# A change to a kernel

A Trainium2 kernel in Tile for eight cores. Each change is traced through the code before it is run; then its result is given, and at the end why.

## The reference

~~~python
import numpy as np
import jax
import jax.numpy as jnp
def _softmax(x, axis=-1):
    return jax.nn.softmax(x, axis=axis)
def _gelu(x):
    return jax.nn.gelu(x, approximate=True)
def _silu(x):
    return jax.nn.silu(x)
def _sigmoid(x):
    return jax.nn.sigmoid(x)
def _layernorm(x, axis=-1, eps=1e-05):
    m = jnp.mean(x, axis=axis, keepdims=True)
    v = jnp.var(x, axis=axis, keepdims=True)
    return (x - m) / jnp.sqrt(v + eps)
def _scatter_add(tgt, idx, src, axis=0):
    return tgt.at[idx].add(src)
def _segment_sum(src, seg, n):
    return jax.ops.segment_sum(src, seg, n)
kernel_name = 'mk_adj_resnorm_d1_adj_r2_368dfd'
def setup_float32(seed: int=0):
    np.random.seed(seed)
    _w = jnp.asarray
    def _rec_inputs():
        import jax
        import jax.numpy as jnp
        _gk = jax.random.key(0)
        x = -0.0005963 + 1.001 * jax.random.normal(jax.random.fold_in(_gk, 1), (2048, 256), jnp.float32)
        _a = jax.random.bernoulli(jax.random.fold_in(_gk, 2), 0.0078125, (2048, 2048))
        _a = jnp.logical_or(_a, jnp.swapaxes(_a, -1, -2))
        _a = jnp.logical_or(_a, jnp.eye(2048, dtype=bool))
        _af = _a.astype(jnp.float32)
        adj = _af
        return (x, adj)
    x, adj = _rec_inputs()
    def _L0_gnn_setup():
        import jax, jax.numpy as jnp
        import numpy as np
        N = 3072
        D_IN = 256
        D_OUT = 256
        DENSITY = 0.005
        key = jax.random.key(0)
        ks = jax.random.split(key, 12)
        x = jax.random.normal(ks[0], (N, D_IN), dtype=jnp.float32)
        adj_a = (jax.random.uniform(ks[1], (N, N)) < DENSITY).astype(jnp.float32)
        adj_b = (jax.random.uniform(ks[2], (N, N)) < DENSITY).astype(jnp.float32)
        W_sa = jax.random.normal(ks[3], (D_IN, D_OUT), dtype=jnp.float32) * (1.414 / np.sqrt(D_IN + D_OUT))
        a_sa = jax.random.normal(ks[4], (1, 2 * D_OUT), dtype=jnp.float32) * (1.414 / np.sqrt(1 + 2 * D_OUT))
        stdv = 1.0 / np.sqrt(D_OUT)
        W_gcnb = jax.random.uniform(ks[5], (D_IN, D_OUT), minval=-stdv, maxval=stdv, dtype=jnp.float32)
        b_gcnb = jax.random.uniform(ks[6], (D_OUT,), minval=-stdv, maxval=stdv, dtype=jnp.float32)
        s = 1.0 / np.sqrt(2 * D_IN)
        Wa = jax.random.uniform(ks[7], (1, 2 * D_IN), minval=-s, maxval=s, dtype=jnp.float32)
        ba = jax.random.uniform(ks[8], (1,), minval=-s, maxval=s, dtype=jnp.float32)
        Wb = jax.random.uniform(ks[9], (1, 2 * D_IN), minval=-s, maxval=s, dtype=jnp.float32)
        bb = jax.random.uniform(ks[10], (1,), minval=-s, maxval=s, dtype=jnp.float32)
        return {'x': x, 'adj_a': adj_a, 'adj_b': adj_b, 'W_sa': W_sa, 'a_sa': a_sa, 'W_gcnb': W_gcnb, 'b_gcnb': b_gcnb, 'Wa': Wa, 'ba': ba, 'Wb': Wb, 'bb': bb}
    _L0_gnn_all = _L0_gnn_setup()
    _L0_gnn_in = {k: v for k, v in _L0_gnn_all.items() if k in ('W_sa', 'a_sa', 'W_gcnb', 'b_gcnb', 'Wa', 'ba', 'Wb', 'bb')}
    del _L0_gnn_all
    return {'x': x, 'adj': adj, 'L0_gnn_W_sa': _L0_gnn_in['W_sa'], 'L0_gnn_a_sa': _L0_gnn_in['a_sa'], 'L0_gnn_W_gcnb': _L0_gnn_in['W_gcnb'], 'L0_gnn_b_gcnb': _L0_gnn_in['b_gcnb'], 'L0_gnn_Wa': _L0_gnn_in['Wa'], 'L0_gnn_ba': _L0_gnn_in['ba'], 'L0_gnn_Wb': _L0_gnn_in['Wb'], 'L0_gnn_bb': _L0_gnn_in['bb']}
def reference_float32(x, adj, L0_gnn_W_sa, L0_gnn_a_sa, L0_gnn_W_gcnb, L0_gnn_b_gcnb, L0_gnn_Wa, L0_gnn_ba, L0_gnn_Wb, L0_gnn_bb):
    import jax
    import jax.numpy as jnp
    def _L0_gnn_ref(x, adj_a, adj_b, W_sa, a_sa, W_gcnb, b_gcnb, Wa, ba, Wb, bb):
        import jax, jax.numpy as jnp
        import numpy as np
        N = 3072
        D_IN = 256
        D_OUT = 256
        DENSITY = 0.005
        type_sum_a = adj_a @ x
        type_sum_b = adj_b @ x
        attn_a = jax.nn.sigmoid(jnp.concatenate([type_sum_a, x], axis=1) @ Wa.T + ba)
        attn_b = jax.nn.sigmoid(jnp.concatenate([type_sum_b, x], axis=1) @ Wb.T + bb)
        h = x @ W_sa
        Hd = h.shape[1]
        s_left = h @ a_sa[0, :Hd]
        s_right = h @ a_sa[0, Hd:]
        scores = s_left[:, None] + s_right[None, :]
        e = jnp.where(adj_a != 0, jnp.exp(-jax.nn.leaky_relu(scores, 0.01)), 0.0)
        attn = e / (jnp.sum(e, axis=1, keepdims=True) + 1e-05)
        x_a = attn @ h
        x_b = adj_b @ (x @ W_gcnb) + b_gcnb
        return jax.nn.sigmoid(attn_a * x_a + attn_b * x_b)
    x = _layernorm(x + _L0_gnn_ref(x, adj, adj, L0_gnn_W_sa, L0_gnn_a_sa, L0_gnn_W_gcnb, L0_gnn_b_gcnb, L0_gnn_Wa, L0_gnn_ba, L0_gnn_Wb, L0_gnn_bb), axis=-1)
    return x
_drawn_inputs = setup_float32
def setup_float32(seed=0):
    import zlib
    import numpy as np
    out = dict(_drawn_inputs(seed))
    spreads = {}
    factors = {'L0_gnn_a_sa': 5.401, 'L0_gnn_b_gcnb': 8.0, 'L0_gnn_Wa': 4.394}
    for name, (base, spread) in spreads.items():
        noise = np.random.default_rng([zlib.crc32(name.encode()), seed]).standard_normal(out[name].shape)
        drawn = base * np.exp(spread * noise) if base else spread * noise
        out[name] = jnp.asarray(drawn.astype(out[name].dtype))
    for name, factor in factors.items():
        out[name] = (out[name] * factor).astype(out[name].dtype)
    return out
def setup_inputs():
    return {k: jnp.asarray(v).astype(jnp.bfloat16) for k, v in setup_float32(0).items()}
def reference(**inputs):
    out = reference_float32(**{k: v.astype(jnp.float32) for k, v in inputs.items()})
    return jax.tree.map(lambda v: v.astype(jnp.bfloat16), out)
~~~

## The kernel

This version passes the check below.

~~~python
import math
import concourse.bass as bass
import concourse.tile as tile
from concourse import mybir
from concourse.libnrt import ArmIdentity
from concourse.masks import make_identity
from concourse.replica_groups import get_dma_mask_from_physical, logical_to_physical_core_id
BF = mybir.dt.bfloat16
F32 = mybir.dt.float32
ACT = mybir.ActivationFunctionType
ALU = mybir.AluOpType
AX = mybir.AxisListType
P = 128
N = 2048
D = 256
R = 256
NT = N // P
NODE = 128
NWARM = 10
def input_shard_spec():
    return {"adj": (("core_a", "core_b", "hbm"), None)}
def kernel(tc, ins, outs):
    nc = tc.nc
    x, adj = ins["x"], ins["adj"]
    W_sa, a_sa = ins["L0_gnn_W_sa"], ins["L0_gnn_a_sa"]
    W_g, b_g = ins["L0_gnn_W_gcnb"], ins["L0_gnn_b_gcnb"]
    Wa, ba, Wb, bb = (ins["L0_gnn_" + k] for k in ("Wa", "ba", "Wb", "bb"))
    out = outs[0]
    PE, V, S, G = nc.tensor, nc.vector, nc.scalar, nc.gpsimd
    def mm(o, l, r, start=False, stop=False):
        PE.matmul(o, lhsT=l, rhs=r, start=start, stop=stop, skip_group_check=True)
    with (
        tc.sbuf_pool(name="sb", bufs=1) as sb,
        tc.psum_pool(name="ps", bufs=1) as ps,
        tc.manual_schedule(),
    ):
        wsa = sb.tile([P, 2, D], BF, name="wsa")
        acol = sb.tile([P, 4], BF, name="acol")
        arow = sb.tile([1, 2 * D], BF, name="arow")
        xown = sb.tile([P, 2, D], BF, name="xown")
        x_sb = sb.tile([P, NT, D], BF, name="x_sb")
        adj_sb = sb.tile([P, 2, N], BF, name="adj_sb")
        wgx = sb.tile([P, 2, D + 2], BF, name="wgx")
        brow = sb.tile([P, 2], BF, name="brow")
        bbc = sb.tile([P, D], BF, name="bbc")
        vb = sb.tile([P, 2, D], F32, name="vb")
        half = sb.tile([P, 1], F32, name="half")
        wc = sb.tile([P, 2, 4], BF, name="wc")
        wcol = sb.tile([P, 2, 4], BF, name="wcol")
        slp = sb.tile([P, 2, 2], BF, name="slp")
        ident = sb.tile([P, P], BF, name="ident")
        ones = sb.tile([P, R], BF, name="ones")
        mhalf = sb.tile([P, 2], F32, name="mhalf")
        lneps = sb.tile([P, 1], F32, name="lneps")
        every = [sb.tile([P, 7, D], BF, name=f"every{t}") for t in range(2)]
        mine = [sb.tile([P, D], BF, name=f"mine{t}") for t in range(2)]
        st = sb.tile([P, 2, 9], F32, name="st")
        junk = sb.tile([P, 1], F32, name="junk")
        sro = sb.tile([P, 2], F32, name="sro")
        srg = sb.tile([P, 8, 2], F32, name="srg")
        dhg = [sb.tile([P, 8, D + 2], BF, name=f"dhg{t}") for t in range(2)]
        def load_x(eng, lo, hi):
            eng.dma_start(out=x_sb[:, lo:hi, :], in_=x[P * lo : P * hi, :].rearrange("(t p) d -> p t d", p=P))
        def load_adj(eng, q):
            eng.dma_start(
                out=adj_sb[:, :, 512 * q : 512 * q + 512],
                in_=adj[:, 512 * q : 512 * q + 512].rearrange("(t p) j -> p t j", t=2),
            )
        nc.sync.dma_start(out=wsa[:], in_=W_sa.rearrange("(c p) d -> p c d", p=P))
        load_adj(nc.sync, 0)
        nc.sync.dma_start(out=arow[:], in_=a_sa[:, :])
        pid = S.partition_id()
        S.dma_start(out=xown[:], in_=x[bass.ds(pid * R, R), :].rearrange("(t p) d -> p t d", t=2))
        load_x(nc.sync, 0, 4)
        load_adj(nc.sync, 1)
        load_adj(nc.sync, 2)
        load_x(nc.sync, 4, 8)
        load_x(nc.sync, 8, 12)
        V.memset(ones[:], 1.0)
        V.memset(brow[:], 0.0)
        make_identity(nc, ident[:])
        G.memset(mhalf[:], -0.5)
        G.memset(half[:], 0.5)
        G.memset(lneps[:], math.log(1e-5))
        S.activation(junk[:], lneps[:], ACT.Exp)
        for t in range(2):
            V.memset(every[t][:], 0.0)
        V.memset(st[:, :, 6:8], 0.0)
        V.memset(st[:, :, 8:9], 4e-5 * D)
        pm = ps.tile([P, 512], F32, name="pm")
        psl = ps.tile([P, 512], F32, name="psl")
        pT = ps.tile([P, 2, R], F32, name="pT")
        pz = [ps.tile([P, 512], F32, name=f"pz{t}") for t in range(2)]
        def tr_tile(dt, name):
            return ps.tile([P, 1024 if dt == BF else 512], dt, name=name, tag="tr", bufs=3)
        adjT = sb.tile([P, NT, R], BF, name="adjT")
        e1 = sb.tile([P, NT, R], BF, name="e1")
        dm = sb.tile([P, NT, R], BF, name="dm")
        e2 = sb.tile([P, NT, R], BF, name="e2")
        down = sb.tile([P, 2], F32, name="down")
        dho = [sb.tile([P, D + 2], BF, name=f"dho{t}") for t in range(2)]
        xTo = sb.tile([P, 2, R], BF, name="xTo")
        eps = sb.tile([P, 2], F32, name="eps")
        wsaT = sb.tile([P, 2, D], BF, name="wsaT")
        Tb = sb.tile([P, 2, R], BF, name="Tb")
        gate = sb.tile([P, 2, 4], F32, name="gate")
        v1 = sb.tile([P, 2, D], F32, name="v1")
        rs = sb.tile([P, 2], F32, name="rs")
        x2 = sb.tile([P, 2, D], BF, name="x2")
        mv = sb.tile([P, 2, 2], F32, name="mv")
        rstd = sb.tile([P, 2], F32, name="rstd")
        z = [sb.tile([P, D], F32, name=f"z{t}") for t in range(2)]
        th = [sb.tile([P, D], BF, name=f"th{t}") for t in range(2)]
        y = [sb.tile([P, D], BF, name=f"y{t}") for t in range(2)]
        pas = {}
        def warm(n):
            for _ in range(n):
                mm(pz[1][:, 0:R], ones[:, 0:P], ones[:], start=True, stop=True)
        def nsr(j):
            return srg[:, j // 2, j % 2 : j % 2 + 1]
        def adj_transposes(q, lo=0, hi=4, into=None):
            dst = tr_tile(BF, f"pa{q}")[:] if into is None else into
            for u in range(lo, hi):
                pas[4 * q + u] = dst
                j = 4 * q + u
                for t in range(2):
                    PE.transpose(
                        dst[:, u * R + t * P : u * R + t * P + P], adj_sb[:, t, j * P : j * P + P], ident[:]
                    )
        def adj_evac(q, copy, lo=0, hi=4):
            copy(adjT[:, 4 * q + lo : 4 * q + hi, :].rearrange("p t i -> p (t i)"), pas[4 * q + lo][:, R * lo : R * hi])
        def t_mms(q, lo=0, hi=4):
            for j in range(4 * q + lo, 4 * q + hi):
                for c in range(2):
                    mm(pT[:, c, :], x_sb[:, j, c * P : c * P + P], adjT[:, j, :],
                       start=j == 0 and c == 0, stop=j == NT - 1)
        def p_mms(t, par, qs=range(4)):
            for j in (4 * q + 2 * u + par for q in qs for u in range(2)):
                mm(pz[t][:, 0 : D + 1], e2[:, j, t * P : t * P + P], dhg[par][:, j // 2, 0 : D + 1],
                   start=j == 0, stop=j == NT - 1)
        def exps(par, qs):
            for j in (4 * q + 2 * u + par for q in qs for u in range(2)):
                S.activation(e1[:, j, :], psl[:, 0:R], ACT.Exp, bias=nsr(j))
        def masks(q):
            js = slice(4 * q, 4 * q + 4)
            V.tensor_scalar(dm[:, js, :], adjT[:, js, :], 0.0, None, op0=ALU.not_equal)
        def mins(par, q):
            w = (slice(None), slice(4 * q + par, 4 * q + 4, 2), slice(None))
            V.tensor_tensor(e2[w], e1[w], dm[w], op=ALU.min)
        def own_rows(t):
            S.activation(dho[t][:, 0:D], pz[1][:, t * D : t * D + D], ACT.Copy, scale=down[:, t : t + 1])
            G.tensor_copy(dho[t][:, D : D + 2], down[:, t : t + 1].to_broadcast([P, 2]))
        def spread(t):
            return cc.remote_dma_broadcast_einops(
                dhg[t][:], dho[t][:], remote_sem=cc.sems[1 + t], repeat="R p f -> S p R f"
            )
        with tc.collective(replica_groups=[list(range(8))], shared_outs=[srg[:], dhg[0][:], dhg[1][:]], sems=3) as cc:
            for o, src in enumerate((ba, bb)):
                G.dma_start(out=brow[0:1, o : o + 1], in_=src.rearrange("(o d) -> o d", o=1))
            warm(NWARM)
            ptw = tr_tile(BF, "ptw")
            for dc in range(2):
                for kc in range(2):
                    PE.transpose(
                        ptw[:, dc * D + kc * P : dc * D + kc * P + P], wsa[:, kc, dc * P : dc * P + P], ident[:]
                    )
            V.tensor_copy(wsaT[:].rearrange("p a b -> p (a b)"), ptw[:, 0:512])
            adj_transposes(0, 0, 2)
            pac = pm[:, 8:12]
            for c in range(4):
                mm(pac[:, c : c + 1], arow[:, P * c : P * c + P], ones[0:1, 0:1], start=c == 0, stop=True)
            V.tensor_copy(acol[:], pac)
            adj_evac(0, S.copy, 0, 2)
            pxo = [tr_tile(BF, "pxo"), pz[0][:].bitcast(BF)]
            for kc in range(2):
                for t in range(2):
                    PE.transpose(pxo[kc][:, t * P : t * P + P], xown[:, t, kc * P : kc * P + P], ident[:])
            pw = pm[:, 16:20].rearrange("p (k s) -> p k s", k=2)
            for kc in range(2):
                for dc in range(2):
                    mm(pw[:, kc, :], wsaT[:, dc, kc * P : kc * P + P],
                       acol[:].rearrange("p (s c) -> p c s", s=2)[:, dc, :],
                       start=kc == 0 and dc == 0, stop=dc == 1)
            V.tensor_copy(xTo[:, 0, :], pxo[0][:, 0:R])
            V.tensor_scalar(wcol[:, :, 0:2], pw, -0.99, None, op0=ALU.mult)
            V.tensor_copy(xTo[:, 1, :], pxo[1][:, 0:R])
            V.scalar_tensor_tensor(
                wcol[:, :, 2:4], in0=pw, scalar=-0.99, in1=wcol[:, :, 0:2], op0=ALU.mult, op1=ALU.subtract
            )
            adj_transposes(0, 2, 4, into=tr_tile(BF, "pa0b")[:])
            adj_evac(0, S.copy, 2, 4)
            t_mms(0, 0, 1)
            psc = pm[:, 32:36].rearrange("p (t s) -> p t s", t=2)
            for t in range(2):
                for k, (kc, v) in enumerate(((0, 0), (1, 0), (0, 2), (1, 2))):
                    mm(psc[:, t, :], xTo[:, kc, t * P : t * P + P], wcol[:, kc, v : v + 2],
                       start=t == 0 and k == 0, stop=k == 3)
            V.tensor_copy(sro[:], psc[:, :, 1])
            V.memset(adj_sb[:, 0, 1536:1537], 0.0)
            t_mms(0, 1, 2)
            inc = cc.remote_dma_broadcast_einops(srg[:], sro[:], remote_sem=cc.sems[0], repeat="R p f -> S p R f")
            load_adj(nc.sync, 3)
            load_x(nc.sync, 12, 16)
            with nc.allow_non_contiguous_dma(reason="small columns"):
                for g, w in enumerate((Wa, Wb)):
                    nc.sync.dma_start(out=wc[:, g, :], in_=w.rearrange("o (c p) -> p (o c)", p=P))
            nc.sync.dma_start(out=wgx[:, :, 0:D], in_=W_g.rearrange("(c p) d -> p c d", p=P))
            nc.sync.dma_start(out=bbc[:], in_=b_g.rearrange("(o d) -> o d", o=1).to_broadcast([P, D]))
            V.tensor_copy(slp[:, :, 0], psc[:, :, 0])
            V.tensor_tensor(slp[:, :, 1], psc[:, :, 0], slp[:, :, 0], op=ALU.subtract)
            S.activation(down[:], psc[:, :, 1], ACT.Exp, scale=0.01 / 0.99)
            for t in range(2):
                for kc in range(2):
                    mm(pz[1][:, t * D : t * D + D], xTo[:, kc, t * P : t * P + P], wsa[:, kc, :],
                       start=t == 0 and kc == 0, stop=kc == 1)
            own_rows(0)
            incs = [inc, spread(0)]
            adj_transposes(1)
            adj_evac(1, V.tensor_copy)
            for t in range(2):
                for v in range(2):
                    mm(psl[:, t * P : t * P + P], slp[:, t, v : v + 1].to_broadcast([P, P]), ident[:],
                       start=t == 0 and v == 0, stop=v == 1)
            S.activation(eps[:], psc[:, :, 0], ACT.Exp, bias=lneps[:], scale=-0.01 / 0.99)
            own_rows(1)
            incs.append(spread(1))
            for sem, n, buf in zip(cc.sems, incs, (srg, dhg[0], dhg[1])):
                cc.wait_inc(sem, n, acquire=[buf[:]])
        with tc.collective(replica_groups=[list(range(8))], shared_outs=[every[0][:], every[1][:]], sems=4) as cc:
            adj_transposes(2)
            adj_evac(2, V.tensor_copy)
            t_mms(0, 2, 4)
            exps(0, range(4))
            t_mms(1)
            adj_transposes(3)
            t_mms(2)
            G.tensor_copy(wgx[:, :, D : D + 2], wc[:, :, 0:2].rearrange("p g c -> p c g"))
            masks(0)
            masks(1)
            mins(0, 0)
            mins(0, 1)
            masks(2)
            adj_evac(3, V.tensor_copy)
            t_mms(3)
            mins(0, 2)
            masks(3)
            mins(0, 3)
            exps(1, range(4))
            for q in range(4):
                mins(1, q)
                if q == 2:
                    V.tensor_copy(Tb[:].rearrange("p a b -> p (a b)"), pT[:].rearrange("p a b -> p (a b)"))
            V.tensor_scalar(x2[:], xown[:], 2.0, None, op0=ALU.mult)
            pv = [tr_tile(F32, f"pv{t}") for t in range(2)]
            def value_mms(t):
                ts = slice(t * P, t * P + P)
                mm(pv[t][:, D : D + 2], ones[:, 0:P], brow[:], start=True)
                for c in range(2):
                    mm(pv[t][:, D : D + 2], xTo[:, c, ts], wc[:, :, 2 + c])
                for c in range(2):
                    mm(pv[t][:, 0 : D + 2], Tb[:, c, ts], wgx[:, c, :], stop=c == 1)
            def gates(t):
                S.activation(gate[:, t, 0:2], pv[t][:, D : D + 2], ACT.Tanh, scale=0.5)
            def value_bias(t):
                V.tensor_tensor(vb[:, t, :], pv[t][:, 0:D], bbc[:], op=ALU.add)
            def value_gate(t):
                S.activation(gate[:, t, 0:2], gate[:, t, 0:2], ACT.Identity, bias=half[:], scale=0.5)
            def value_scale(t):
                S.activation(v1[:, t, :], vb[:, t, :], ACT.Copy, scale=gate[:, t, 1:2])
            p_mms(0, 0)
            value_mms(0)
            value_mms(1)
            p_mms(0, 1)
            p_mms(1, 0)
            p_mms(1, 1)
            def rs_add(t):
                V.tensor_add(rs[:, t : t + 1], pz[t][:, D : D + 1], eps[:, t : t + 1])
            def rs_inv(t):
                V.reciprocal(rs[:, t : t + 1], rs[:, t : t + 1])
            def rs_gate(t):
                V.tensor_mul(rs[:, t : t + 1], rs[:, t : t + 1], gate[:, t, 0:1])
            def gated(t):
                V.scalar_tensor_tensor(
                    z[t][:], in0=pz[t][:, 0:D], scalar=rs[:, t : t + 1], in1=v1[:, t, :], op0=ALU.mult, op1=ALU.add
                )
                S.activation(th[t][:], z[t][:], ACT.Tanh, scale=0.5)
            def norm_y(t):
                V.tensor_tensor(y[t][:], th[t][:], x2[:, t, :], op=ALU.add)
            def norm_rstd(t):
                V.bn_aggr(mv[:, t, :], st[:, t, :])
                if t == 0:
                    G.tensor_tensor(rstd[:, 0:1], mv[:, 0, 1:2], mhalf[:, 0:1], op=ALU.pow)
                else:
                    S.activation(rstd[:, 1:2], mv[:, 1, 1:2], ACT.Abs_reciprocal_sqrt)
            def norm_out(t):
                V.tensor_scalar(
                    mine[t][:], y[t][:], mv[:, t, 0:1], rstd[:, t : t + 1], op0=ALU.subtract, op1=ALU.mult
                )
            def send(t):
                for arm in tc.SwitchCoreId([mybir.EngineType.Pool], n=NODE):
                    rank = arm.logical % 8
                    base = arm.logical - rank
                    if rank == 0:
                        if t == 0:
                            cc.wait_entry_barrier(synchronizes=[every[0][:], every[1][:]])
                        incs = 0
                        for r in range(1, 8):
                            m = get_dma_mask_from_physical(logical_to_physical_core_id(base + r), arm.pa.phys)
                            incs += m.bit_count()
                        cc.wait_inc(cc.sems[t], incs, acquire=[every[t][:]])
                    else:
                        dst = ArmIdentity(logical_to_physical_core_id(base), n=NODE)
                        m = get_dma_mask_from_physical(arm.pa.phys, dst.pa.phys)
                        cc.remote_dma(
                            every[t][:, rank - 1, :], mine[t][:], remote_sem=cc.sems[t], local_sem=cc.sems[2 + t],
                            pid=dst.pa.pnc, routing_id=dst.pa.rid, dma_engine_mask=m,
                        )
            def sends_done():
                for arm in tc.SwitchCoreId([mybir.EngineType.Pool], n=NODE):
                    rank = arm.logical % 8
                    if rank:
                        dst = logical_to_physical_core_id(arm.logical - rank)
                        m = get_dma_mask_from_physical(arm.pa.phys, dst)
                        for t in range(2):
                            cc.wait_inc(cc.sems[2 + t], m.bit_count(), acquire_for_writing=[mine[t][:]])
            for t in range(2):
                gates(t)
                value_gate(t)
                value_bias(t)
                value_scale(t)
            rs_add(0)
            rs_inv(0)
            rs_gate(0)
            gated(0)
            norm_y(0)
            V.bn_stats(st[:, 0, 0:6], y[0][:])
            norm_rstd(0)
            norm_out(0)
            send(0)
            rs_add(1)
            rs_inv(1)
            rs_gate(1)
            gated(1)
            norm_y(1)
            V.bn_stats(st[:, 1, 0:6], y[1][:])
            norm_rstd(1)
            norm_out(1)
            send(1)
            sent = G.memset(junk[:], 0.0)
            sends_done()
        oview = out.rearrange("(r t p) d -> t p r d", t=2, p=P)
        for t in range(2):
            nc.sync.dma_start(out=oview[t, :, 0, :], in_=mine[t][:])
        stores = [nc.sync.dma_start(out=oview[t, :, 1:8, :], in_=every[t][:]) for t in range(2)]
        tc.add_manual_dep(stores[0].ins, sent.ins.name,
            mybir.DependencyInfo(mybir.DependencyClass.Sync, mybir.DependencyReason.DATA), reason="sends first")
~~~

## The check

Each version is built for the chip and then run in the instruction-level simulator with its race detector on. The run must end, and the outputs must be finite and agree with the reference within bounds. A version can fail by a data race, a semaphore race, a deadlock, NaN or inf, wrong values, a read of memory that it has not written, or a refusal by the build. The simulator fills memory that was never written with NaN and refuses most reads of bytes that still belong to an earlier tile. Tile gives a tile its slot at its first write; tiles of one tag take their slots in the order in which the code first writes them, while other ready work may be reordered; a deadlock over slots is found when the kernel is built. The race detector takes semaphore waits and drains, with what follows from them, as order. Queue order serves between TensorE's matmuls and transposes, except in the row-tile case below; on another engine it does not order a compute instruction's write after an earlier compute instruction's read, whatever the distance. It also counts as data races, when nothing orders them, two engines on one PSUM bank and 32-partition quadrant, reads included; two matmuls from different row tiles of one tiling mode into one bank and quadrant; and two Pool instructions in which different Q7 cores both read or both write the same 16 partitions, the cores being counted from each operand's start partition. A wait on an engine's compute instruction covers its earlier compute instructions. Most reads of SBUF or PSUM bytes last written under another tensor's name are refused, padding included.

## Change 1, to the kernel above

~~~diff
--- before.py
+++ after.py
@@ -106,6 +106,7 @@
         gate = sb.tile([P, 2, 4], F32, name="gate")
         v1 = sb.tile([P, 2, D], F32, name="v1")
         rs = sb.tile([P, 2], F32, name="rs")
+        iga = sb.tile([P, 2], F32, name="iga")
         x2 = sb.tile([P, 2, D], BF, name="x2")
         mv = sb.tile([P, 2, 2], F32, name="mv")
         rstd = sb.tile([P, 2], F32, name="rstd")
@@ -241,14 +242,15 @@
             mins(0, 1)
             masks(2)
             adj_evac(3, V.tensor_copy)
+            mins(0, 2)
+            p_mms(0, 0, (0,))
             t_mms(3)
-            mins(0, 2)
             masks(3)
             mins(0, 3)
             exps(1, range(4))
             for q in range(4):
                 mins(1, q)
-                if q == 2:
+                if q == 0:
                     V.tensor_copy(Tb[:].rearrange("p a b -> p (a b)"), pT[:].rearrange("p a b -> p (a b)"))
             V.tensor_scalar(x2[:], xown[:], 2.0, None, op0=ALU.mult)
             pv = [tr_tile(F32, f"pv{t}") for t in range(2)]
@@ -267,18 +269,18 @@
                 S.activation(gate[:, t, 0:2], gate[:, t, 0:2], ACT.Identity, bias=half[:], scale=0.5)
             def value_scale(t):
                 S.activation(v1[:, t, :], vb[:, t, :], ACT.Copy, scale=gate[:, t, 1:2])
-            p_mms(0, 0)
+            p_mms(0, 0, range(1, 4))
             value_mms(0)
             value_mms(1)
             p_mms(0, 1)
             p_mms(1, 0)
             p_mms(1, 1)
-            def rs_add(t):
-                V.tensor_add(rs[:, t : t + 1], pz[t][:, D : D + 1], eps[:, t : t + 1])
-            def rs_inv(t):
+            def row_scale(t):
+                V.scalar_tensor_tensor(
+                    rs[:, t : t + 1], in0=pz[t][:, D : D + 1], scalar=eps[:, t : t + 1], in1=iga[:, t : t + 1],
+                    op0=ALU.add, op1=ALU.mult,
+                )
                 V.reciprocal(rs[:, t : t + 1], rs[:, t : t + 1])
-            def rs_gate(t):
-                V.tensor_mul(rs[:, t : t + 1], rs[:, t : t + 1], gate[:, t, 0:1])
             def gated(t):
                 V.scalar_tensor_tensor(
                     z[t][:], in0=pz[t][:, 0:D], scalar=rs[:, t : t + 1], in1=v1[:, t, :], op0=ALU.mult, op1=ALU.add
@@ -327,20 +329,19 @@
                 gates(t)
                 value_gate(t)
                 value_bias(t)
+            for t in range(2):
+                V.tensor_scalar(iga[:, t : t + 1], gate[:, t, 0:1], 1e-20, None, op0=ALU.max)
+                V.reciprocal(iga[:, t : t + 1], iga[:, t : t + 1])
                 value_scale(t)
-            rs_add(0)
-            rs_inv(0)
-            rs_gate(0)
+            row_scale(0)
             gated(0)
             norm_y(0)
             V.bn_stats(st[:, 0, 0:6], y[0][:])
             norm_rstd(0)
+            row_scale(1)
+            gated(1)
             norm_out(0)
             send(0)
-            rs_add(1)
-            rs_inv(1)
-            rs_gate(1)
-            gated(1)
             norm_y(1)
             V.bn_stats(st[:, 1, 0:6], y[1][:])
             norm_rstd(1)
~~~

### Trace

1. Hunks in the diff's order.
 - (a) adds `iga`, SBUF F32 `[P, 2]`, untagged pool `sb`.
 - (b) moves `mins(0, 2)` above `t_mms(3)` in the text, and puts `p_mms(0, 0, (0,))` on PE before `t_mms(3)`; this touches `pz[0]`, `e2`, `dhg[0]`.
 - (c) moves the `Tb` copy from `q == 2` to `q == 0`; this touches `pT`, `Tb`.
 - (d) cuts the later call to `p_mms(0, 0, range(1, 4))`.
 - (e) replaces `rs_add`, `rs_inv`, `rs_gate` by `row_scale`, which reads `pz[t]`, `eps`, `iga` and writes `rs`.
 - (f) adds a max and a reciprocal on V into `iga`, and moves `value_scale` to a second loop.
 - (g) moves row scaling and `gated(1)` ahead of `norm_out(0)` and `send(0)`.

2. Hunk (a). Who writes `iga` before it is read? `V.tensor_scalar(iga[:, t : t + 1], gate[:, t, 0:1], 1e-20, None, op0=ALU.max)` writes both columns, for t=0 and t=1, before `row_scale(0)`. The in-place reciprocal follows under the same name. The growth is 8 bytes per partition plus padding. The large tiles (`x_sb`, `adj_sb`, `adjT`, `e1`, `dm`, `e2` at 8192 bytes each, `dhg` near 8 KiB, `every` at 7 KiB) leave the total far below the limit.

3. Hunk (b), the accumulation. With qs=(0,), `j in (4 * q + 2 * u + par ...)` gives j=0 and j=2. At j=0 `start` is true, and bank `pz[0]` has its bits cleared. The later `range(1, 4)` gives 4, 6, 8, 10, 12, 14, all with start false; `p_mms(0, 1)` then gives 1, 3, ..., 15, with stop at 15. So the sixteen terms each occur once, with one start, issued first.
 Does anything disturb the bits in between? `t_mms(3)` runs between the halves and writes `pT`, which is `[P, 2, 256]` F32, exactly 2 KiB, its own bank. The Trainium skill's page on PSUM limits a clear to the bank and quadrants written, so `pz[0]` keeps its bits. `value_mms` starts in `pv[t]`, tiles of tag `tr`, again other banks: `pm`, `psl`, `pT`, two `pz` and three `tr` make eight.

4. Hunk (b), earlier content of `pz[0]`. The first collective used it as `pxo[1]`, read by `V.tensor_copy(xTo[:, 1, :], pxo[1][:, 0:R])`. Could the earlier matmul overwrite it too soon? The view comes from the same tile `pz[0]`, so Tile records that V read and makes the start matmul wait for it. Moreover `xTo` is consumed by matmuls in the first collective, earlier on PE. The old `pz[0]` data are dead.

5. Hunk (b), operands. `e2[:, j, t * P : ...]` for j=0, 2 comes from `mins(0, 0)`, whose slice is 0 to 4 step 2, hence j=0 and 2. That call stands before the matmul, as do `exps(0, range(4))` and `masks(0)`. `dhg[0][:, j // 2, 0 : D + 1]` uses rows 0 and 1, which arrive by `spread(0)` and are acquired at the first collective's end by `cc.wait_inc(sem, n, acquire=[buf[:]])`. Both are ordered as dependencies.
 Does a later V write meet these reads? `mins(0, 1)` writes 4 and 6, `mins(0, 2)` writes 8 and 10, `mins(1, 0)` writes 1 and 3. None shares an element. If the tracker used covering ranges, `mins(1, 0)` would merely wait for PE.

6. Does that form a cycle? The schedule is manual, so each engine follows the text. PE at `p_mms(0, 0, (0,))` needs V up to `mins(0, 0)`. V before that needs `adj_evac(2)`, whose transposes precede on PE, and S's `exps(0, ...)`, which needs `psl` and `srg`, both from the first collective. V next reaches `adj_evac(3)`; its transposes `adj_transposes(3)` are already ahead on PE. Then PE does `t_mms(3)`, which needs `adj_evac(3)`, before it in the text. Every wait points backwards in the text. Relative V order is unchanged by the move of `mins(0, 2)`, as `t_mms(3)` is a PE call.
 Tag `tr` keeps its order: `ptw`, `pa0`, `pxo`, `pa0b`, `pa1`, `pa2`, `pa3`, `pv0`, `pv1`. The slots that `pv0` and `pv1` need belonged to `pa1` and `pa2`, both evacuated earlier.

7. Hunk (c). Is `pT` complete when `Tb` is copied after `mins(1, 0)`? The last writer is `t_mms(3)`, with j=12 to 15, printed earlier, so V waits for it. After that nothing writes `pT`. While V reads that bank PE proceeds to `pz[0]`, which is a different bank, so the collision rule is not met. V is held there, delaying `mins(1, 1)` onward, but `t_mms(3)` needs none of those.

8. Hunk (e), operand rules. `in0=pz[t][:, D : D + 1]` is the only PSUM tensor; `eps` is an F32 pointer scalar in SBUF, `iga` an F32 SBUF tensor, all `[P, 1]` from partition 0. A VectorE instruction may take one PSUM tensor input, so this form is legal. It is no two-SBUF-tensor case either, so the quadrant hang does not arise.
 Algebra: (sum + eps)·(1/gate), then its reciprocal, gives gate/(sum + eps), what the three removed calls gave. `gated` reads `pz[t]`, `rs` and `v1`, and no removed name remains in use.

9. Range. Could `iga` be infinite or its product overflow? The gate is 0.5·tanh + 0.5 and may saturate at 0; the max raises it to 1e-20, so the reciprocal is 1e20. The sum is of `min(e1, dm)` with `dm` 0 or 1, times `down` near 1, so at most about 2048. The product is at most about 2e23, finite. The lowest `eps` is about 1e-5, keeping the product above zero at gate 1. A saturated gate yields `rs` of at most about 1e-15, contributing nothing visible where the exact value is nearly zero as well. A slightly negative table result would also be clamped. The values agree.

10. Hunk (f). On V, `iga[:, t]` needs `value_gate(t)` from S, already queued. On S the order is tanh, identity for both t, then `value_scale`, whose inputs `vb` (V) and `gate[:, t, 1:2]` (S) are written in the first loop. V does not wait for `value_scale` until `gated`. The dependent V pairs (max then reciprocal, `row_scale`'s two operations) are same-engine read-after-write, which the DVE does not make safe by itself; Tile tracks these tile accesses and emits the waits.

11. Hunk (g). `row_scale(1)` and `gated(1)` now precede `norm_out(0)`. They touch `rs[:, 1]`, `z[1]`, `th[1]`, disjoint from t=0's. The gated read of `pz[1]` waits for `p_mms(1, 1)`, last on PE, which waits only on `mins`. `norm_out(0)` needs `rstd[:, 0:1]` from Pool's pow, queued before `send(0)`. Rank 0's blocking Pool wait stalls no V or S work: `norm_rstd(1)` takes the ScalarE branch. Other ranks send without depending on rank 0's later steps. The semaphore calls and counts are untouched.

12. Weighing. No fault was found. The riskiest new access is the early start matmul into `pz[0]`, reading `e2` and `dhg[0]`; `mins(0, 0)` and the acquiring `cc.wait_inc` close its operands, and `start=j == 0` on the first issued term closes the accumulation. The next is the gate's reciprocal, closed by the `ALU.max` at 1e-20. The forecast is that the version passes.

Verdict before the run: it passes the check (chance of passing: 91 in 100).

### Result

The version passed the check.

## Why change 1 passed

A near version produced NaN or inf:

~~~text
concourse.bass_interp.WorkerFailure: Worker process crashed during simulation: 1 (exit code 1), 2 (exit code 1), 3 (exit code 1), 4 (exit code 1), 5 (exit code 1), 6 (exit code 1), 7 (exit code 1), 8 (exit code 1)
Worker 1 raised bass_rust.NonfiniteError: iga_174 has 10 nonfinite elements, 7.8125%
(The other workers' errors are in this exception's `raised`, and on stderr.)
~~~

From that version to this one:

~~~diff
--- before.py
+++ after.py
@@ -281,7 +281,8 @@
                     op0=ALU.add, op1=ALU.mult,
                 )
+                V.reciprocal(rs[:, t : t + 1], rs[:, t : t + 1])
             def gated(t):
                 V.scalar_tensor_tensor(
-                    z[t][:], in0=pz[t][:, 0:D], scalar=rs[:, t : t + 1], in1=v1[:, t, :], op0=ALU.divide, op1=ALU.add
+                    z[t][:], in0=pz[t][:, 0:D], scalar=rs[:, t : t + 1], in1=v1[:, t, :], op0=ALU.mult, op1=ALU.add
                 )
                 S.activation(th[t][:], z[t][:], ACT.Tanh, scale=0.5)
@@ -330,5 +331,6 @@
                 value_bias(t)
             for t in range(2):
-                V.reciprocal(iga[:, t : t + 1], gate[:, t, 0:1])
+                V.tensor_scalar(iga[:, t : t + 1], gate[:, t, 0:1], 1e-20, None, op0=ALU.max)
+                V.reciprocal(iga[:, t : t + 1], iga[:, t : t + 1])
                 value_scale(t)
             row_scale(0)
~~~

The easiest place to break was the new reciprocal of a gate. `gates` and `value_gate` build it as 0.5·tanh(0.5·v) + 0.5, which is exactly 0 once the tanh result reaches -1. `L0_gnn_Wa` is scaled by 4.394, so strongly negative arguments are plausible.

The near version took `V.reciprocal(iga[:, t : t + 1], gate[:, t, 0:1])` with no floor. Its message, `iga_174 has 10 nonfinite elements, 7.8125%`, is 10 of the 128 values of one column, likely rows whose gate was 0.

The passing line `V.tensor_scalar(iga[:, t : t + 1], gate[:, t, 0:1], 1e-20, None, op0=ALU.max)` caps the reciprocal at 1e20. The product with a sum of at most about 2048 stays near 2e23, inside fp32, and `rs` becomes at most about 1e-15, so the term vanishes as it should. The rule, no inf even in an intermediate, is from the check and the message. Whether the near version's division by inf would have given a right output was not run.

The early `p_mms(0, 0, (0,))` holds because j = 0 is the only start and comes first, `t_mms(3)` writes another bank, and `mins(0, 0)` and the acquiring wait supply its operands.

On a chip. No chip run of this version is shown, and a pass in the simulator leaves that open.

The trace in hindsight. The forecast was right. Step 9 decided it: a saturated gate of 0, the floor of 1e-20, the reciprocal of 1e20 and the product of 2e23 all recount correctly. The near run settles its doubt whether the gate reaches values that need the floor.

Step 11's "Rank 0's blocking Pool wait" is false of `cc.wait_inc`: in `send` it lacks `block_collective=True`, so it executes nothing and by itself holds no engine; later accesses of `every[t]` wait. Its conclusion that V and S are not stalled by that wait stands. Its "waits only on `mins`" is also too narrow: `p_mms(1, 1)` reads `dhg[1]` as well, whose count is declared at the end of the first collective, and it stands in the PE queue behind `value_mms`, which needs `Tb`; neither changes the outcome.

Steps 3, 5 and 6 recount: sixteen terms with one start, eight banks, and `pv0`, `pv1` after `pa1`, `pa2`. The V waits in step 10 rest on Tile's tracking, not on printed lines.

To carry over. When a change replaces a multiplication by a sigmoid-like gate with a reciprocal of that gate, check whether the gate can reach exactly 0 and whether a floor keeps every intermediate finite, the floored reciprocal's later products included.
